# A change to a kernel

A Trainium2 kernel in raw Bass. Each change is traced through the code before it is run; then its result is given, and at the end why.

## The inputs

The reference program's inputs, by name, type and shape:

~~~text
L0_attn_hidden_states: float32 [4, 256, 512]
L0_attn_Wq: float32 [4096, 512]
L0_attn_Wk: float32 [1024, 512]
L0_attn_Wv: float32 [1024, 512]
L0_attn_Wo: float32 [512, 4096]
L0_attn_Wg: float32 [4096, 512]
L0_attn_Win: float32 [32, 512]
L0_attn_dt_bias: float32 [32]
L0_attn_A_log_bias: float32 [32]
L0_attn_gnorm_w: float32 [128]
L0_ffn_w_gate: float32 [1376, 512]
L0_ffn_w_up: float32 [1376, 512]
L0_ffn_w_down: float32 [512, 1376]
L0_c: float32 [4, 512]
L0_wmod: float32 [512, 3072]
~~~

## The kernel

This version passes the check below. Parts that the changes do not touch are left out, as marked.

~~~python
import math
from contextlib import ExitStack
import concourse.bass as bass
from concourse import mybir
ALU = mybir.AluOpType
ACT = mybir.ActivationFunctionType
F32 = mybir.dt.float32
F32R = mybir.dt.float32r
P = 128
B, L, HID = 4, 256, 512
H, KVH, D = 32, 8, 128
CHUNK = 128
# ... lines 13 to 15 left out
KT = HID // P
NT = B * L // P
CPB = L // CHUNK
IT = -(-INTER // P)
HALF = B * L // 2
assert CHUNK == P and D == P and CPB == 2 and HALF == 512 and GRP == 4 and NT == 8
C_ID, C_COST, C_SINT, C_COS, C_SIN, C_TRI, C_SEL, C_END = 0, 128, 384, 640, 896, 1152, 1280, 1288
LANE = 32
# ... lines 24 to 27 left out
W_ORDER = list(range(IT)) + list(range(FIRST_W))
FFN = [(i, it, half) for i, it in enumerate(W_ORDER)
       for half in ((0,) if i < FIRST_W else (1,) if i >= IT else (0, 1))]
LAST_OF = {i: max(e for e, f in enumerate(FFN) if f[0] == i) for i in range(len(W_ORDER))}
# ... lines 32 to 44 left out
SA, CA, GA, SB, CB, GB = range(6)
MODS = (SA, CA, GA, GB, SB, CB)
def split_hi(engine, hi, full):
    return engine.tensor_copy(hi, full)
def split_lo(engine, lo, full, hi):
    return engine.tensor_tensor(lo, full, hi.bitcast(F32), ALU.subtract)
def three_products(pe, out, w_hi, w_lo, x_hi, x_lo, first, last):
    pe.matmul(out, w_hi, x_hi, start=first, stop=False)
    pe.matmul(out, w_hi, x_lo, start=False, stop=False)
    return pe.matmul(out, w_lo, x_hi, start=False, stop=last)
def build(nc, x_in, cT_in, wmod_in, wq_in, wg_in, wkv_in, wo_in, win_in, rows_in, gnorm_in,
          wgu_in, wd_in, cst_in, out):
    modrow = nc.dram_tensor("modrow", (2, B * HID), F32, kind="Internal").ap()
    gT_dram = nc.dram_tensor("gT_dram", (H, B * L), F32, kind="Internal").ap()
    with ExitStack() as outer:
# ... lines 60 to 65 left out
        x1 = sb("x1", [P, NT, HID])
        hT_hi = sb("hT_hi", [P, KT, B * L], F32R, "right")
        hT_lo = sb("hT_lo", [P, KT, B * L], F32R, "right")
        tok = sb("tok", [P, NT, 3, H])
        modT = sb("modT", [P, 4, KT, B])
        gnorm = sb("gnorm", [P, 1])
        raw_pair = sb("raw_pair", [P, KT, 2 * P])
        norm_rows = [sb("stats", [P, NT, 6]), sb("mv", [P, NT, 2]), sb("var", [P, NT]),
                     sb("rstd", [P, NT])]
        ident = cst[:, C_ID:C_ID + P]
        layer(nc, outer, place, cst, x1, hT_hi, hT_lo, tok, modT, gnorm, ident, modrow, gT_dram,
              x_in, cT_in, wmod_in, wq_in, wg_in, wkv_in, wo_in, win_in, rows_in,
              gnorm_in, cst_in, wgu_in, wd_in, out, norm_rows, raw_pair)
class Norm:
    def __init__(self, ctx, nc, rows, x1, hT_hi, hT_lo, shift, scale, ident, banks, hf):
        def sem(name):
            return ctx.enter_context(nc.semaphore(name))
        self.nc, self.x1, self.hT_hi, self.hT_lo = nc, x1, hT_hi, hT_lo
        self.shift, self.scale, self.ident = shift, scale, ident
        self.stats, self.mv, self.var, self.rstd = rows
        self.hf, self.ps = hf, banks
        self.stats_done = sem("stats_done")
        self.mv_done = sem("mv_done")
        self.var_done = sem("var_done")
        self.lnvar_done = sem("lnvar_done")
        self.rstd_done = sem("rstd_done")
        self.xn_done = sem("xn_done")
# ... lines 93 to 99 stand in the diff
        dve.wait_ge(self.stats_done, t + 1)
        nc.vector.bn_aggr(self.mv[:, t], self.stats[:, t]).then_inc(self.mv_done, 1)
    def half(self, i):
        return slice(i * NT // 2, (i + 1) * NT // 2)
    def vector_var(self, dve, i):
        dve.wait_ge(self.mv_done, (i + 1) * NT // 2)
        self.nc.vector.tensor_scalar(self.var[:, self.half(i)], self.mv[:, self.half(i), 1], EPS, None,
                                     ALU.add).then_inc(self.var_done, 1)
# ... lines 108 to 119 left out
                .then_inc(self.xn_done, 1)
    def tensor_turn(self, pe, b):
        pe.wait_ge(self.xn_done, 2 * b + 2)
        for c in range(CPB):
            for k in range(KT):
                last = self.nc.tensor.transpose(self.ps[b][:, c, k * P:(k + 1) * P],
                                                self.x1[:, 2 * b + c, k * P:(k + 1) * P], self.ident)
        last.then_inc(self.turned, 1)
# ... lines 128 to 134 stand in the diff
                self.ps[b][:, :, k * P:(k + 1) * P], ACT.Identity,
                bias=self.shift[:, k, b:b + 1], scale=self.scale[:, k, b:b + 1])
        last.then_inc(self.hf_done, 1)
# ... lines 138 to 147 stand in the diff
    with ExitStack() as inner:
        def sb(name, shape, dt=F32, side=None):
            tensor = ctx.enter_context(nc.sbuf_tensor(name, shape, dt, side=side))
            place[name] = nc.sbuf_top if side else nc.sbuf_base - 4 * math.prod(shape[1:])
            return tensor
        def over(name, shape, dt, address):
            return nc.alloc_sbuf_tensor_at(name, shape, dt, offset=address)
        def sem(name):
            return ctx.enter_context(nc.semaphore(name))
# ... lines 157 to 167 left out
        scal = sb("scal", [P, NT, 3, GRP])
# ... lines 169 to 185 left out
        pairs = [ctx.enter_context(nc.psum_tensor(n, [P, 2, HALF], F32)) for n in ("ps_q_gt", "ps_kv_x", "ps_s_y", "ps_ss_o")]
        ps_q, ps_g, ps_kv, ps_x, ps_s, ps_y, ps_ss, ps_o = (pair[:, i] for pair in pairs for i in range(2))
        sel = sb("sel", [P, C_END - C_SEL])
        gate_mag, gate_T = (sb(n, [P, 2, B, KT]) for n in ("gate_mag", "gate_T"))
        silu_c = cross[:, 3].rearrange("p (k m) -> p k m", k=KT)
        win, win_hi = (w[:].rearrange("p (k h) -> p k h", k=KT) for w in (q_cos, sq_parts))
        win_lo = prob_hi
        rows = cross[:, 1, 0:2 * H].rearrange("p (r h) -> p r h", r=2)
        rate = cross[:, 1, 2 * H:3 * H]
        cT, sig_c = (cross[:, 2, i * KT * B:(i + 1) * KT * B] for i in range(2))
        z1, za, zs, zs2, zq, gdec = (
            raw_o[:, i // 2, i % 2 * NT * H:(i % 2 + 1) * NT * H].rearrange("p (t h) -> p t h", h=H)
            for i in range(6))
        zT = gT = [prob[0:H].rearrange("p h i -> p (h i)"), rms[0:H]]
        tri = cross[:, 0]
# ... lines 201 to 209 stand in the diff
        norm = Norm(ctx, nc, norm_rows, x1, hT_hi, hT_lo, modT[:, 0], modT[:, 1], ident,
                    [pairs[1], pairs[3], pairs[2], pairs[3]], hf)
        grow = raw_o
        x_again = [raw[:].rearrange("p k d -> p (k d)") for raw in (raw_q, raw_g)] \
            + [qT[:, 0, i] for i in range(GRP)] + [sg[:, 0, i] for i in range(2)]
        sq_whole = over("sq_whole", [P, HALF], F32, place["sq_sum"])
        w_hi, w_lo = (over(n, [P, 2, KT, 2 * P], F32R, place[at])
                      for n, at in (("wgu_hi", "wq_hi"), ("wgu_lo", "wq_lo")))
        raw_w = [raw_pair, over("raw_gu", [P, KT, 2 * P], F32, place["sg"] + 2 * TILE)]
        hf2 = over("hf2", [P, 2, KT, L], F32, place["wg_hi"])
# ... lines 220 to 230 left out
        for e, (i, it, half) in enumerate(FFN):
            a_hi[it, half] = over(f"a_hi{it}_{half}", [P, HALF], F32R, homes[2 * e])
            a_lo[it, half] = over(f"a_lo{it}_{half}", [P, HALF], F32R, homes[2 * e + 1])
        spare = homes[2 * len(FFN):]
        raw_d = [over(f"raw_d{i}", [P, HID], F32, at) for i, at in
                 enumerate(spare + [place["cst"] + 4 * C_COST + i * TILE for i in range(2)])]
# ... lines 237 to 241 left out
        for i in range(IT - D_FIRST):
            d_hi.append(hT_hi[:].rearrange("p k n -> p (k n)")[:, i * HID:(i + 1) * HID])
            d_lo.append(hT_lo[:].rearrange("p k n -> p (k n)")[:, i * HID:(i + 1) * HID])
        d_hi, d_lo = ([d if i >= D_FIRST else d[:] for i, d in enumerate(half)] for half in (d_hi, d_lo))
        res = [over(f"res{i}", [P, HID], F32, place[n] + D_FIRST * TILE)
               for i, n in enumerate(("wg_hi", "wg_lo"))]
        stats, mv, var, rstd = norm_rows
        cosT = cst[:, C_COST:C_COST + L].unsqueeze(1).broadcast_to([P, 2, L])
        sinT = cst[:, C_SINT:C_SINT + L].unsqueeze(1).broadcast_to([P, 2, L])
        cos_k = cst[:, C_COS:C_COS + L].rearrange("p (c d) -> p c d", c=CPB)
        sin_k = cst[:, C_SIN:C_SIN + L].rearrange("p (c d) -> p c d", c=CPB)
# ... lines 253 to 285 left out
        kT_done = sem("kT_done")
# ... lines 287 to 314 left out
        small_loaded = sem("small_loaded")
# ... lines 316 to 318 left out
        rows_ready = sem("rows_ready")
        rows_copied = sem("rows_copied")
        mod_turned = sem("mod_turned")
        modT_done = sem("modT_done")
        win_split = sem("win_split")
        rate_done = sem("rate_done")
        zT_ready = sem("zT_ready")
        zT_copied = sem("zT_copied")
# ... lines 327 to 330 left out
        gT_ready = sem("gT_ready")
        gT_copied = sem("gT_copied")
# ... lines 333 to 335 left out
        guard = sem("guard")
        gate_turned = sem("gate_turned")
        gate_copied = sem("gate_copied")
# ... lines 339 to 366 left out
        alo_done = sem("alo_done")
# ... lines 368 to 378 left out
        def group_slice(g, b, size):
            g = g + 1 if b == B - 1 else g
            return bass.ds(g * size, size)
        def groups(engine, step, between):
            with engine.Fori(0, KVH - 1) as g:
                for t in range(NT):
# ... lines 385 to 395 left out
        def down_bank(t):
            return (ps_s, ps_y)[t % 2]
        @block.sync
        def _(sp):
            def load_mod(m):
                sp.dma_start(wmod[m], wmod_in[m]).then_inc(mod_loaded[m], 16)
# ... lines 402 to 408 left out
            def load_kv(g):
                sp.dma_start(raw_kv[:], wkv_in[bass.ds(g, 1)].rearrange("o p k d -> (o p) k d"))\
                    .then_inc(kv_loaded, 16)
# ... lines 412 to 414 left out
            def load_dec(g, b):
                bn = (b + 1) % B
                src = gT_dram[group_slice(g, b, GRP), bn * L:(bn + 1) * L]
                sp.dma_start(dec[:, bn % 2].rearrange("p h c i -> p h (c i)"),
                             src.partition_broadcast(P)).then_inc(dec_loaded, 16)
            sp.dma_start(cT, cT_in).then_inc(c_loaded, 16)
            for half in range(2):
                a = half * NT // 2
                sp.dma_start(x1[:, a:a + NT // 2], x_in[a:a + NT // 2].rearrange("t p n -> p t n"))\
                    .then_inc(x_loaded[half], 16)
# ... lines 425 to 438 stand in the diff
            sp.wait_ge(norm.turned, B)
            load_mod(CB)
            load_head(0, 3)
            sp.wait_ge(rows_ready, KT * len(MODS))
            for half in range(2):
                a = half * NT // 2
                sp.dma_start(x1[:, a:a + NT // 2], wo_hi[:].bitcast(F32)).then_inc(zeros_done, 16)
            for i in range(2):
                sp.wait_ge(gT_copied, i + 1)
# ... lines 448 to 453 left out
            sp.wait_ge(gate_copied, 1)
            for i in range(2):
                sp.dma_start(modrow[i].rearrange("(m p) -> m p", p=P),
                             gate_rows[:, i * P:(i + 1) * P]).then_inc(rows_stored, 16)
            sp.wait_ge(rows_stored, 32)
            def step(g, t, project, next_batch, next_group):
# ... lines 460 to 468 left out
                if next_group and t == 2:
                    sp.wait_ge(kv_split, g + 1)
                    load_kv(g + 1)
# ... lines 472 to 498 left out
            sp.wait_ge(residual[1], NT - POOL_TILES)
# ... lines 500 to 511 left out
            for t in range(NT):
                sp.wait_ge(res_done, t + 1)
                sp.dma_start(out[t], res[t % 2][:]).then_inc(out_stored[t % 2], 16)
            for s in range(2):
                sp.wait_ge(out_stored[s], 16 * (NT // 2))
        @block.tensor
        def _(pe):
            def q_block(g, t, first=False):
                half, j = (t // 4 + 1) % 2, t % 4
                gw = g + 1 if t >= 4 else g
                pe.wait_ge(wh_split, gw * 4 + (j + 1))
                if not first:
                    pe.wait_ge(qcos_done, g * 8 + (t + 4))
                for k in range(KT):
                    cut = slice(half * HALF, (half + 1) * HALF)
                    last = three_products(nc.tensor, ps_q, wq_hi[:, j, k], wq_lo[:, j, k],
                                          hT_hi[:, k, cut], hT_lo[:, k, cut], k == 0, k == KT - 1)
                last.then_inc(q_ready, 1)
            def g_block(g, t, k_from, k_to, first=False):
# ... lines 531 to 533 left out
                for k in range(k_from, k_to):
                    cut = slice(half * HALF, (half + 1) * HALF)
                    last = three_products(nc.tensor, ps_g, wg_hi[:, j, k], wg_lo[:, j, k],
                                          hT_hi[:, k, cut], hT_lo[:, k, cut], k == 0, k == KT - 1)
                if k_to == KT:
                    last.then_inc(g_ready, 1)
            def kv_chunk(g, b, c):
                bn = (b + 1) % B
                cut = slice((bn * CPB + c) * P, (bn * CPB + c + 1) * P)
                for k in range(KT):
                    last = three_products(nc.tensor, ps_kv[:, c * 2 * D:(c + 1) * 2 * D],
                                          hT_hi[:, k, cut], hT_lo[:, k, cut],
                                          wkv_hi[:, k], wkv_lo[:, k], k == 0, k == KT - 1)
                if c == CPB - 1:
                    last.then_inc(kv_ready, 1)
            def kv_batch(g, b):
                gw = g + 1 if b == B - 1 else g
                pe.wait_ge(kv_split, gw + 1)
                if b >= 0:
                    pe.wait_ge(kT_done, g * 4 + (b + 1))
                for c in range(CPB):
                    kv_chunk(g, b, c)
            def k_turn(g, b):
                pe.wait_ge(kr_done, g * 4 + (b + 2))
                pe.wait_ge(v_done, g * 4 + (b + 2))
                for c in range(CPB):
                    last = nc.tensor.transpose(ps_kv[:, c * P:(c + 1) * P], kr[:, c], ident)
                last.then_inc(kt_ready, 1)
            def out_product(g, t):
# ... lines 563 to 566 left out
                for h in range(GRP):
                    if h == 2 and t <= 1:
                        pe.wait_ge(wo_late, g + (t + 1))
                    last = three_products(nc.tensor, ps_o, z_hi[:, h], z_lo[:, h],
                                          wo_hi[:, h], wo_lo[:, h], h == 0, h == GRP - 1)
                last.then_inc(o_ready, 1)
            def mod_rows(m):
                pe.wait_ge(mod_loaded[m], 16)
                for k in range(KT):
                    nc.tensor.matmul(ps_rows[m][k * LANE:(k + 1) * LANE], silu_c[:, k], wmod[m][:, k],
                                     start=True, stop=True).then_inc(rows_ready, 1)
            def mod_turn(slot):
                pe.wait_ge(rows_copied, slot + 1)
                part = mod_part[slot % 2]
                for k in range(KT):
                    last = nc.tensor.matmul(ps_modT[:, slot, k], part[:, k * P:(k + 1) * P], sel[:, 0:B],
                                            start=True, stop=True)
                last.then_inc(mod_turned, 1)
            def softplus_argument(i):
                for k in range(KT):
                    cut = slice(i * HALF, (i + 1) * HALF)
                    last = three_products(nc.tensor, ps_zT[i], win_hi[:, k], win_lo[:, k],
                                          hT_hi[:, k, cut], hT_lo[:, k, cut], k == 0, k == KT - 1)
                last.then_inc(zT_ready, 1)
# ... lines 591 to 597 stand in the diff
                for t in range(NT):
                    if t % 4 == 0:
                        pe.wait_ge(zT_copied, t // 4 + 1)
                    last = nc.tensor.transpose(ps_z[:, t], zT[t // 4][:, t % 4 * P:(t % 4 + 1) * P],
                                               ident[0:H, 0:H])
                last.then_inc(z_ready, 1)
            def cumulative():
                pe.wait_ge(chain, CHAIN_G)
                pe.wait_ge(small_loaded, 64)
                def turned(i):
                    for t in range(4 * i, 4 * i + 4):
                        last = nc.tensor.matmul(ps_gT[i][0:H, t % 4 * P:(t % 4 + 1) * P], gdec[:, t],
                                                tri, start=True, stop=True)
                    last.then_inc(gT_ready, 1)
# ... lines 612 to 614 left out
                    .then_inc(cum_ready, 1)
                turned(1)
            pe.wait_ge(siluc_done, 3)
            pe.wait_ge(sel_loaded, 16)
            mod_rows(SA)
            mod_turn(0)
            mod_rows(CA)
            pe.wait_ge(cst_loaded, 16)
# ... lines 623 to 661 stand in the diff
            pe.wait_ge(late_modT_done, 2)
            def scores(g, t):
                b, c, half = t // 2, t % 2, t // 4
                pe.wait_ge(kT_done, g * 4 + (b + 1))
                pe.wait_ge(rope_done, g * 8 + (4 * half + 4))
                nc.tensor.matmul(ps_s.rearrange("p (h i) -> p h i", h=GRP),
                                 kT[:, b % 2, c * P:(c + 1) * P], qT[:, half, :, rows_of(t)],
                                 start=True, stop=True).then_inc(s_ready, 1)
            def y_product(g, t):
                b, c = t // 2, t % 2
                if c == 1:
                    pe.wait_ge(cross_done, g * 4 + (b + 1))
                    nc.tensor.matmul(ps_y, v[:, b % 2], cross[:].rearrange("p h i -> p (h i)"),
# ... lines 675 to 678 left out
                nc.tensor.matmul(ps_y, v_hi[:, b % 2, c], p_hi, start=c == 0, stop=False)
                nc.tensor.matmul(ps_y, v_lo[:, b % 2, c], p_hi, start=False, stop=False)
                pe.wait_ge(plo_done, g * 8 + (t + 1))
                nc.tensor.matmul(ps_y, v_hi[:, b % 2, c], p_lo, start=False, stop=True)\
                    .then_inc(y_ready, 1)
            def cross_scores(g, t):
                b, half = t // 2, t // 4
                nc.tensor.matmul(ps_x.rearrange("p (h i) -> p h i", h=GRP),
# ... lines 687 to 693 left out
            def step(g, t, project, next_batch, next_group):
# ... lines 695 to 698 left out
                if project:
                    q_block(g, t)
# ... lines 701 to 716 left out
            def ln_turn(s):
# ... lines 718 to 721 left out
                bank = (pairs[0], pairs[0], pairs[1], ps_s.unsqueeze(1), ps_y.unsqueeze(1))[s]
                for c in range(count):
                    for k in range(KT):
                        last = nc.tensor.transpose(bank[:, c, k * P:(k + 1) * P],
                                                   xn2[:, (first + c) % 4, k * P:(k + 1) * P], ident)
                last.then_inc(turned2, 1)
            def ffn_gate(e):
                i, it, half = FFN[e]
# ... lines 730 to 739 left out
                ffn_product(ps_g, i % 2, half, 0).then_inc(gate_ready, 1)
            def ffn_up(e):
                i, it, half = FFN[e]
                if e > 0:
                    pe.wait_ge(prod_done, e)
                ffn_product(ps_q, i % 2, half, 1).then_inc(up_ready, 1)
            def ffn_product(bank, s, half, u):
                cut, cols = slice(half * HALF, (half + 1) * HALF), slice(u * P, (u + 1) * P)
                for k in range(KT):
                    last = three_products(nc.tensor, bank, w_hi[:, s, k, cols], w_lo[:, s, k, cols],
                                          hT_hi[:, k, cut], hT_lo[:, k, cut], k == 0, k == KT - 1)
                return last
            def down_product(t, k):
                cut = slice(t % 4 * P, t % 4 * P + P)
                last = three_products(nc.tensor, down_bank(t), a_hi[k, t // 4][:, cut], a_lo[k, t // 4][:, cut],
                                      d_hi[k], d_lo[k], k == 0, k == IT - 1)
                if k == IT - 1:
                    last.then_inc(down_ready, 1)
# ... lines 758 to 762 left out
            pe.wait_ge(kT_done, g * 4 + 3)
# ... lines 764 to 792 left out
            ffn_gate(1)
            out_product(g, 8)
            ffn_up(1)
            ln_turn(2)
            ln_turn(3)
            ffn_gate(2)
            ln_turn(4)
            ffn_up(2)
# ... lines 801 to 812 stand in the diff
        @block.scalar
        def _(act):
            def swap(g, t, first=False):
                act.wait_ge(q_ready, g * 8 + (t + 5))
                if not first:
                    act.wait_ge(rope_done, g * 8 + (t + 4))
                nc.scalar.activation(q_sin[0:64], ps_q[64:128, :], ACT.Copy)
                nc.scalar.activation(q_sin[64:128], ps_q[0:64, :], ACT.Copy).then_inc(swap_done, 1)
            def exp_gate(g, t):
                act.wait_ge(g_ready, g * 8 + (t + 5))
                nc.scalar.activation(sig[:], ps_g, ACT.Exp, scale=-1.0).then_inc(esig_done, 1)
# ... lines 824 to 834 left out
            def decays(g, t):
                bn, c = t // 2 % B, t % 2
# ... lines 837 to 839 left out
                for h in range(GRP):
                    cell = dec[:, bn % 2, h, c]
                    last = nc.scalar.activation(cell, cell, ACT.Exp,
                                                bias=scal[:, bn * CPB + c, 0, h:h + 1])
                last.then_inc(dec_done, 1)
            def copy_v(g, b):
                act.wait_ge(kv_ready, g * 4 + (b + 2))
                ps_v = ps_kv.rearrange("p (c d) -> p c d", c=CPB)[:, :, D:2 * D]
                nc.scalar.activation(v[:, (b + 1) % 2], ps_v[:, 0], ACT.Copy)
                nc.scalar.activation(v_hi[:, (b + 1) % 2], ps_v, ACT.Copy).then_inc(v_done, 1)
            def round_squares(g, t):
                act.wait_ge(sqsum_done, g * 8 + (t + 1))
                nc.scalar.activation(sq_parts[0:64], sq_sum[:], ACT.Copy).then_inc(sqhi_done, 1)
            def copy_kT(g, b):
                act.wait_ge(kt_ready, g * 4 + (b + 2))
                nc.scalar.activation(kT[:, (b + 1) % 2], ps_kv[:, 0:CPB * P], ACT.Copy)\
                    .then_inc(kT_done, 1)
            def copy_rows(n):
                act.wait_ge(rows_ready, KT * (n + 1))
                if n >= 2:
                    act.wait_ge(mod_turned, n - 1)
                nc.scalar.activation(mod_part[n % 2], ps_rows[MODS[n]], ACT.Copy).then_inc(rows_copied, 1)
            def split_head_hi(g, j):
                act.wait_ge(wh_loaded, g * 128 + 32 * (j + 1))
                nc.scalar.activation(wq_hi[:, j], raw_q[:], ACT.Copy)
                nc.scalar.activation(wg_hi[:, j], raw_g[:], ACT.Copy).then_inc(wh_hi_done, 1)
            def split_kv_hi(g):
                act.wait_ge(kv_loaded, g * 16 + 16)
                nc.scalar.activation(wkv_hi[:], raw_kv[:], ACT.Copy).then_inc(kv_hi_done, 1)
            def copy_zT(i):
                act.wait_ge(zT_ready, i + 1)
                nc.scalar.activation(zT[i], ps_zT[i][0:H], ACT.Copy).then_inc(zT_copied, 1)
            def copy_gT(i):
                act.wait_ge(gT_ready, i + 1)
                nc.scalar.activation(gT[i], ps_gT[i][0:H], ACT.Copy).then_inc(gT_copied, 1)
# ... lines 875 to 877 left out
            act.dma_start(tri, cst_in[:, C_TRI:C_SEL]).then_inc(small_loaded, 16)
            act.dma_start(win, win_in).then_inc(small_loaded, 16)
            act.dma_start(rows, rows_in.partition_broadcast(P)).then_inc(small_loaded, 16)
            act.dma_start(gnorm[:], gnorm_in).then_inc(small_loaded, 16)
            act.wait_ge(c_loaded, 16)
            nc.scalar.activation(sig_c, cT, ACT.Exp, scale=-1.0).then_inc(sigc_done, 1)
            copy_rows(0)
            norm.scalar_rstd(act, 0)
# ... lines 886 to 901 stand in the diff
            norm.scalar_modulate(act, 3)
            swap(0, -4, True)
            split_head_hi(0, 2)
            exp_gate(0, -4)
# ... lines 906 to 920 stand in the diff
            sigmoid(0, -2)
            copy_gT(0)
            act.wait_ge(cum_ready, 1)
            nc.scalar.activation(tok[:, :, 0], ps_z, ACT.Copy, scale=-1.0).then_inc(exp_done, 1)
            copy_gT(1)
# ... lines 926 to 935 stand in the diff
            act.wait_ge(zeros_done, 32)
            act.wait_ge(gT_stored, 32)
            act.wait_ge(ones_done, 1)
            def squares(g, t):
                act.wait_ge(y_ready, g * 8 + (t + 1))
                nc.scalar.activation(sq_sum[:], ps_y[0:64], ACT.Square)
                nc.scalar.activation(sq_top[:], ps_y[64:128], ACT.Square).then_inc(sq_done, 1)
            def inverse_rms(g, t):
# ... lines 944 to 948 left out
            def split_o_hi(g):
                act.wait_ge(o_ready, g * 8 + 1)
                act.wait_ge(wo_loaded, g * 16 + 16)
                nc.scalar.activation(wo_hi[:, 0:2], raw_o[:, 0:2], ACT.Copy).then_inc(wo_hi_done, 1)
            def split_late_o_hi(g):
                nc.scalar.activation(wo_hi[:, 2:4], raw_o[:, 2:4], ACT.Copy).then_inc(wo_late_hi, 1)
            def split_prob_hi(g, t):
                act.wait_ge(prob_done, g * 8 + (t + 1))
                nc.scalar.activation(prob_hi[:], prob[:], ACT.Copy).then_inc(phi_done, 1)
            def split_z_hi(g, t):
                act.wait_ge(z_done, g * 8 + (t + 1))
                nc.scalar.activation(z_hi[:], z[:], ACT.Copy).then_inc(zhi_done, 1)
            def step(g, t, project, next_batch, next_group):
# ... lines 962 to 966 left out
                if next_group and t == GRP + 1:
                    split_kv_hi(g + 1)
# ... lines 969 to 989 left out
            def squares_whole(g, t):
                act.wait_ge(y_ready, g * 8 + (t + 1))
                act.wait_ge(ss_ready, g * 8 + t)
                nc.scalar.activation(sq_whole[:], ps_y, ACT.Square).then_inc(sq_done, 1)
            def split_w_hi(i):
# ... lines 995 to 997 left out
                nc.scalar.activation(w_hi[:, i % 2], raw_w[i % 2][:], ACT.Copy).then_inc(whi_done, 1)
# ... lines 999 to 1005 left out
            def ln_modulate(s):
# ... lines 1007 to 1011 left out
                bank = (pairs[0], pairs[0], pairs[1], ps_s.unsqueeze(1), ps_y.unsqueeze(1))[s]
                for k in range(KT):
                    last = nc.scalar.activation(
# ... lines 1015 to 1017 left out
                last.then_inc(hf2_done, 1)
            def ffn_exp(e):
                act.wait_ge(gate_ready, e + 1)
                if e >= 2:
                    act.wait_ge(alo_done, e - 1)
                nc.scalar.activation(prod[e % 2], ps_g, ACT.Exp, scale=-1.0).then_inc(fexp_done, 1)
# ... lines 1024 to 1028 left out
            def ffn_silu(e):
                act.wait_ge(gate_ready, e + 1)
                act.wait_ge(alo_done, e - 1)
                nc.scalar.activation(prod[e % 2], ps_g, ACT.Silu).then_inc(gate_used, 1)
            def ffn_hi(e):
                i, it, half = FFN[e]
                act.wait_ge(prod_done, e + 1)
                nc.scalar.activation(a_hi[it, half][:], prod[e % 2], ACT.Copy).then_inc(ahi_done, 1)
            def split_d_hi(k):
                act.wait_ge(d_loaded[0 if k < D_AT_ONCE else 1 + (k - D_AT_ONCE) // 2],
                            16 * D_AT_ONCE if k < D_AT_ONCE else 32)
                nc.scalar.activation(d_hi[k], raw_d[k][:] if k < D_AT_ONCE else raw_d[k], ACT.Copy)\
# ... lines 1041 to 1091 left out
            for e in range(EARLY_E, len(FFN)):
                i, it, half = FFN[e]
# ... lines 1094 to 1097 left out
                if e == len(FFN) - 4:
                    for k in range(D_FIRST):
                        split_d_hi(k)
            act.wait_ge(up_ready, len(FFN))
# ... lines 1102 to 1104 left out
        def _(dve):
            def split_head_lo_g(g, j):
                dve.wait_ge(wh_hi_done, g * 4 + (j + 1))
                split_lo(nc.vector, wg_lo[:, j], raw_g[:], wg_hi[:, j])
            def split_head_lo_q(g, j):
                split_lo(nc.vector, wq_lo[:, j], raw_q[:], wq_hi[:, j]).then_inc(wh_split, 1)
# ... lines 1111 to 1113 left out
            def split_kv_lo(g):
                dve.wait_ge(kv_hi_done, g + 1)
                split_lo(nc.vector, wkv_lo[:], raw_kv[:], wkv_hi[:]).then_inc(kv_split, 1)
            def split_o_lo(g):
                dve.wait_ge(wo_hi_done, g + 1)
                split_lo(nc.vector, wo_lo[:, 0:2], raw_o[:, 0:2], wo_hi[:, 0:2]).then_inc(wo_split, 1)
            def copy_scalars(g, b, first=False):
                t0 = (b + 1) % B * CPB
# ... lines 1122 to 1126 left out
            def split_v_lo(g, b):
                bn = (b + 1) % B
                dve.wait_ge(v_done, g * 4 + (b + 2))
                ps_v = ps_kv.rearrange("p (c d) -> p c d", c=CPB)[:, :, D:2 * D]
                split_lo(nc.vector, v_lo[:, bn % 2], ps_v, v_hi[:, bn % 2]).then_inc(vlo_done, 1)
            def rotate_k(g, b, t=0):
                ps_k = ps_kv.rearrange("p (c d) -> p c d", c=CPB)
                dve.wait_ge(v_done, g * 4 + (b + 2))
                if b >= 0:
                    dve.wait_ge(rope_done, g * 8 + min(t + 4, NT))
# ... lines 1137 to 1144 left out
            def rotate_q_cos(g, t):
# ... lines 1146 to 1148 left out
                nc.vector.tensor_tensor(q_cos[:].rearrange("p (b i) -> p b i", b=2),
                                        ps_q.rearrange("p (b i) -> p b i", b=2), cosT, ALU.mult)\
# ... lines 1151 to 1160 left out
            def gate(g, t):
                half, j = (t // 4 + 1) % 2, t % 4
                dve.wait_ge(sig_done, g * 8 + (t + 5))
                nc.vector.scalar_tensor_tensor(sg[:, half, j], ps_g, gnorm[:], sig[:],
                                               ALU.mult, ALU.mult).then_inc(sg_done, 1)
            def add_out(g, t):
                dve.wait_ge(o_ready, g * 8 + (t + 1))
                nc.vector.tensor_tensor(x1[:, (t - 1) % NT], x1[:, (t - 1) % NT], ps_o, ALU.add)\
                    .then_inc(sums_done, 1)
            def softplus_before_exp():
                dve.wait_ge(z_ready, 1)
                nc.vector.tensor_tensor(z1, ps_z, rows[:, 0].unsqueeze(1).broadcast_to([P, NT, H]),
# ... lines 1173 to 1196 left out
            def decay_rates():
# ... lines 1198 to 1204 left out
                nc.vector.scalar_tensor_tensor(gdec, tok[:, :, 1], -1.0,
                                               rate.unsqueeze(1).broadcast_to([P, NT, H]),
# ... lines 1207 to 1221 left out
            def late_modT(slot, offset):
                dve.wait_ge(mod_turned, len(MODS))
                nc.vector.tensor_scalar(modT[:, slot - 2], ps_modT[:, slot], offset, None, ALU.add)\
                    .then_inc(late_modT_done, 1)
            def guard_gates():
                raw = ps_modT[:, 2:4].rearrange("p m k b -> p m b k")
# ... lines 1228 to 1234 left out
                nc.vector.scalar_tensor_tensor(gate_T[:], gate_mag[:], 0.25, gate_T[:], ALU.max, ALU.mult)\
                    .then_inc(guard, 1)
            dve.wait_ge(sigc_done, 1)
            nc.vector.tensor_scalar(sig_c, sig_c, 1.0, None, ALU.add).then_inc(siluc_done, 1)
            dve.wait_ge(siluc_done, 1)
            nc.vector.reciprocal(sig_c, sig_c).then_inc(siluc_done, 1)
            dve.wait_ge(siluc_done, 2)
            dve.wait_ge(silu_zero, 1)
# ... lines 1243 to 1267 stand in the diff
            dve.wait_ge(win_split, 2)
            split_v_lo(0, -1)
            rotate_k(0, -1)
            norm.vector_split_hi(dve, 2)
            norm.vector_split_hi(dve, 3)
            rotate_q_cos(0, -4)
            split_head_lo(0, 2)
            cap(0, -4)
# ... lines 1276 to 1282 left out
            gate(0, -3)
            softplus_series(1)
            rotate_q_add(0, -3)
            decay_rates()
            split_head_lo(0, 3)
            guard_gates()
            rotate_q_cos(0, -2)
            rotate_q_add(0, -2)
# ... lines 1291 to 1303 stand in the diff
                tile = t % NT
                dve.wait_ge(s_ready, g * 8 + (t + 1))
                dve.wait_ge(dec_done, g * 8 + (t + 1))
                for h in range(GRP):
                    last = nc.vector.scalar_tensor_tensor(
                        prob[:, h], ps_s[:, h * P:(h + 1) * P], scal[:, tile, 1, h:h + 1],
                        dec[:, tile // 2 % 2, h, tile % 2], ALU.mult, ALU.mult)
                last.then_inc(prob_done, 1)
            def cross_probabilities(g, t):
# ... lines 1313 to 1315 left out
                for h in range(GRP):
                    last = nc.vector.scalar_tensor_tensor(
                        cross[:, h], ps_x[:, h * P:(h + 1) * P], scal[:, t, 2, h:h + 1],
                        expg[:, h], ALU.mult, ALU.mult)
                last.then_inc(cross_done, 1)
# ... lines 1321 to 1323 left out
            def gated_y(g, t):
# ... lines 1325 to 1327 left out
                nc.vector.tensor_tensor(z[:], ps_y.rearrange("p (h i) -> p h i", h=GRP),
                                        sg[:, half, :, rows_of(t)], ALU.mult).then_inc(zz_done, 1)
                dve.wait_ge(sqhi_done, g * 8 + (t + 1))
                split_lo(nc.vector, sq_parts[64:128], sq_sum[:], sq_parts[0:64]).then_inc(sqlo_done, 1)
            def split_prob_lo(g, t, tail=False):
                if tail:
                    dve.wait_ge(prob_done, g * 8 + (t + 1))
                    split_hi(nc.vector, prob_hi[:], prob[:]).then_inc(phi_done, 1)
                dve.wait_ge(phi_done, g * 8 + (t + 1))
                split_lo(nc.vector, prob_lo[:], prob[:], prob_hi[:]).then_inc(plo_done, 1)
# ... lines 1338 to 1342 left out
            def split_z_lo(g, t):
                dve.wait_ge(zhi_done, g * 8 + (t + 2))
                split_lo(nc.vector, z_lo[:], z[:], z_hi[:]).then_inc(zlo_done, 1)
            def step(g, t, project, next_batch, next_group):
# ... lines 1347 to 1362 left out
                if keys:
                    split_kv_lo(g + 1)
# ... lines 1365 to 1376 left out
            def gate_y(g, t):
# ... lines 1378 to 1380 left out
                nc.vector.tensor_tensor(z[:], ps_y.rearrange("p (h i) -> p h i", h=GRP),
# ... lines 1382 to 1390 left out
            def dve_residual(t):
                n = t - POOL_TILES
                dve.wait_ge(sums_done, KVH * NT - (NT - 1) + t + 1)
# ... lines 1394 to 1411 left out
            def ln_hi(s):
                at, full = ln_cut(s)
                dve.wait_ge(hf2_done, s + 1)
                if s >= 2:
                    dve.wait_ge(kv_ready, KVH * B)
                split_hi(nc.vector, hT_hi[:, :, at], full).then_inc(hi2_done, 1)
            def ln_lo(s):
                at, full = ln_cut(s)
                dve.wait_ge(hi2_done, s + 1)
                split_lo(nc.vector, hT_lo[:, :, at], full, hT_hi[:, :, at]).then_inc(lo2_done[1], 1)
            def split_w_lo(i):
                dve.wait_ge(whi_done, i + 1)
                split_lo(nc.vector, w_lo[:, i % 2], raw_w[i % 2][:], w_hi[:, i % 2]).then_inc(wlo_done[1], 1)
# ... lines 1425 to 1428 left out
            def ffn_gated(e):
                dve.wait_ge(fsig_done, e + 1)
                nc.vector.tensor_tensor(prod[e % 2], ps_g, prod[e % 2], ALU.mult).then_inc(gate_used, 1)
            def ffn_prod(e):
                dve.wait_ge(gate_used, e + 1)
                dve.wait_ge(up_ready, e + 1)
                nc.vector.tensor_tensor(prod[e % 2], ps_q, prod[e % 2], ALU.mult).then_inc(prod_done, 1)
            def ffn_lo(e):
                i, it, half = FFN[e]
                dve.wait_ge(ahi_done, e + 1)
                split_lo(nc.vector, a_lo[it, half][:], prod[e % 2], a_hi[it, half][:]).then_inc(alo_done, 1)
            def split_d_lo(k):
                dve.wait_ge(dhi_done, k + 1)
                split_lo(nc.vector, d_lo[k], raw_d[k][:] if k < D_AT_ONCE else raw_d[k], d_hi[k])\
# ... lines 1443 to 1522 left out
            for e in range(EARLY_E, len(FFN)):
                i, it, half = FFN[e]
# ... lines 1525 to 1528 left out
                if e == len(FFN) - 4:
# ... lines 1530 to 1534 left out
            for t in range(NT):
# ... lines 1536 to 1543 left out
        def _(pool):
# ... lines 1545 to 1550 left out
            def split_late_o(g):
                pool.wait_ge(wo_late_hi, g + 1)
                split_lo(nc.gpsimd, wo_lo[:, 2:4], raw_o[:, 2:4], wo_hi[:, 2:4]).then_inc(wo_late, 1)
# ... lines 1554 to 1558 left out
            nc.gpsimd.memset(eps_col[:], EPS)
            nc.gpsimd.memset(future[:], 0.0).then_inc(future_done, 1)
            nc.gpsimd.memset(ones[:].bitcast(F32), 1.0).then_inc(ones_done, 1)
            nc.gpsimd.memset(wo_hi[:].bitcast(F32), 0.0)
            nc.gpsimd.memset(wo_lo[:, 0:2].bitcast(F32), 0.0).then_inc(wo_split, 1)
            nc.gpsimd.memset(wo_lo[:, 2:4].bitcast(F32), 0.0).then_inc(wo_late, 1)
            nc.gpsimd.memset(z_hi[:].bitcast(F32), 0.0).then_inc(zhi_done, 1)
            nc.gpsimd.memset(z_lo[:].bitcast(F32), 0.0).then_inc(zlo_done, 1)
            pool.wait_ge(future_done, 1)
# ... lines 1568 to 1574 stand in the diff
                rotate_q_sin(0, t)
            def step(g, t, project, next_batch, next_group):
                b, c = t // 2, t % 2
                if project:
                    rotate_q_sin(g, t)
                if t == 0:
                    split_late_o(g)
                if c == 0 and next_batch:
                    mask(g, b)
            def residual_tile(t):
                pool.wait_ge(sums_done, KVH * NT - (NT - 1) + t + 1)
# ... lines 1586 to 1588 left out
            def split_w_lo(i):
                pool.wait_ge(whi_done, i + 1)
                split_lo(nc.gpsimd, w_lo[:, i % 2], raw_w[i % 2][:], w_hi[:, i % 2]).then_inc(wlo_done[0], 1)
            def ln_lo(s):
# ... lines 1593 to 1595 left out
                split_lo(nc.gpsimd, hT_lo[:, :, at], full, hT_hi[:, :, at]).then_inc(lo2_done[0], 1)
# ... lines 1597 to 1609 left out
def constants():
# ... lines 1611 to 1613 left out
    cst[:, C_SEL:C_SEL + B] = np.tile(np.eye(LANE)[:, 0:B], (P // LANE, 1))
    cst[:, C_TRI:C_TRI + P] = np.triu(np.ones((P, P)))
    inv = (np.float32(1.0) / np.float32(10000.0) ** (np.arange(0, D, 2, dtype=np.float32) / np.float32(D)))
    ang = np.arange(L, dtype=np.float32)[:, None] * inv.astype(np.float32)
    cos = np.concatenate([np.cos(ang)] * 2, axis=1).astype(np.float32)
    sin = np.concatenate([-np.sin(ang), np.sin(ang)], axis=1).astype(np.float32)
    cst[:, C_COST:C_COST + L] = cos.T
    cst[:, C_SINT:C_SINT + L] = sin.T
    cst[:, C_COS:C_COS + L] = cos.reshape(CPB, P, D).transpose(1, 0, 2).reshape(P, L)
    cst[:, C_SIN:C_SIN + L] = sin.reshape(CPB, P, D).transpose(1, 0, 2).reshape(P, L)
    return cst
def kernel(L0_attn_hidden_states, L0_attn_Wq, L0_attn_Wk, L0_attn_Wv, L0_attn_Wo, L0_attn_Wg,
# ... lines 1626 to 1638 left out
    arrays = {
        "x_in": f(L0_attn_hidden_states).reshape(NT, P, HID),
        "cT_in": f(L0_c).reshape(B, KT, P).transpose(2, 1, 0).reshape(P, KT * B),
# ... lines 1642 to 1658 left out
    out = nc.dram_tensor("out", (NT, P, HID), F32, kind="ExternalOutput").ap()
    build(nc, out=out, **args)
    r = run_bass_kernel_spmd(nc, [arrays], core_ids=[0])
    return r.results[0]["out"].reshape(B, L, HID)
~~~

## The check

Each version is built for the chip and then run in the instruction-level simulator with its race detector on. The run must end, and the outputs must be finite and agree with the reference within bounds. A version can fail by a data race, a semaphore race, a deadlock, NaN or inf, wrong values, a read of memory that it has not written, or a refusal by the build. The simulator fills memory that was never written with NaN and refuses most reads of bytes that still belong to an earlier tile.

## Change 1, to the kernel above

~~~diff
--- before.py
+++ after.py
@@ -93,7 +93,7 @@
         self.turned = sem("turned")
         self.hf_done = sem("hf_done")
         self.hi_done = sem("hi_done")
-        self.lo_done = sem("lo_done")
+        self.lo_done = [sem(f"lo_done_{n}") for n in ("dve", "pool")]
     def vector_stats(self, dve, t):
         nc = self.nc
         nc.vector.bn_stats(self.stats[:, t], self.x1[:, t]).then_inc(self.stats_done, 1)
@@ -128,7 +128,7 @@
     def scalar_modulate(self, act, b):
         act.wait_ge(self.turned, b + 1)
         if b >= 2:
-            act.wait_ge(self.lo_done, b - 1)
+            act.wait_ge(self.lo_done[0], b - 1)
         for k in range(KT):
             last = self.nc.scalar.activation(
                 self.hf[:, b % 2, k].rearrange("p (c i) -> p c i", c=CPB),
@@ -138,10 +138,14 @@
     def vector_split_hi(self, dve, b):
         dve.wait_ge(self.hf_done, b + 1)
         split_hi(self.nc.vector, self.hT_hi[:, :, b * L:(b + 1) * L], self.hf[:, b % 2]).then_inc(self.hi_done, 1)
+    def vector_split_lo(self, dve, b):
+        hi, lo = self.hT_hi[:, :, b * L:(b + 1) * L], self.hT_lo[:, :, b * L:(b + 1) * L]
+        dve.wait_ge(self.hi_done, b + 1)
+        split_lo(self.nc.vector, lo, self.hf[:, b % 2], hi).then_inc(self.lo_done[0], 1)
     def pool_split_lo(self, pool, b):
         hi, lo = self.hT_hi[:, :, b * L:(b + 1) * L], self.hT_lo[:, :, b * L:(b + 1) * L]
         pool.wait_ge(self.hi_done, b + 1)
-        split_lo(self.nc.gpsimd, lo, self.hf[:, b % 2], hi).then_inc(self.lo_done, 1)
+        split_lo(self.nc.gpsimd, lo, self.hf[:, b % 2], hi).then_inc(self.lo_done[1], 1)
 def layer(nc, ctx, place, cst, x1, hT_hi, hT_lo, tok, modT, gnorm, ident, modrow, gT_dram,
           x_in, cT_in, wmod_in, wq_in, wg_in, wkv_in, wo_in, win_in, rows_in,
           gnorm_in, cst_in, wgu_in, wd_in, out, norm_rows, raw_pair):
@@ -201,9 +205,9 @@
         hf = dec[:].rearrange("p s h c i -> p s h (c i)")
         gate_rows = dec[0:B * KT, 1, 0].rearrange("p c i -> p (c i)")
         wmod = {SA: qT[:, 1], CA: sg[:, 1], SB: x1[:, 0:4], CB: x1[:, 4:8], GA: qT[:, 1], GB: sg[:, 1]}
-        ps_rows = {SA: ps_q, CA: ps_g, SB: ps_kv, CB: ps_y, GA: ps_kv, GB: ps_y}
+        ps_rows = {SA: ps_q, CA: ps_g, SB: ps_kv, CB: ps_kv, GA: ps_q, GB: ps_g}
         mod_part = [part[:].rearrange("p h i -> p (h i)") for part in (z, expg)]
-        ps_modT = ps_s[:, 0:6 * KT * B].rearrange("p (m k b) -> p m k b", m=6, k=KT)
+        ps_modT = ps_y[:, 0:6 * KT * B].rearrange("p (m k b) -> p m k b", m=6, k=KT)
         ps_z, ps_glast = (ps_o[:, i * NT * H:(i + 1) * NT * H].rearrange("p (t h) -> p t h", h=H)
                           for i in range(2))
         ps_zT = ps_gT = [ps_x, ps_ss]
@@ -425,14 +429,14 @@
                 if half == 0:
                     load_mod(SA)
                     load_mod(CA)
+            load_kv(0)
             load_head(0, 0, True)
-            load_kv(0)
             sp.wait_ge(rows_ready, KT)
             load_mod(GA)
+            sp.wait_ge(rows_ready, 2 * KT)
+            load_mod(GB)
             sp.dma_start(cst[:, C_COST:C_TRI], cst_in[:, C_COST:C_TRI]).then_inc(tables_loaded, 16)
             load_head(0, 1)
-            sp.wait_ge(rows_ready, 2 * KT)
-            load_mod(GB)
             sp.wait_ge(norm.turned, B // 2)
             load_mod(SB)
             load_head(0, 2)
@@ -591,7 +595,7 @@
             def gate_turn():
                 pe.wait_ge(guard, GUARD_END)
                 for i in range(2):
-                    last = nc.tensor.transpose(ps_y[0:B * KT, i * P:(i + 1) * P],
+                    last = nc.tensor.transpose(ps_x[0:B * KT, i * P:(i + 1) * P],
                                                gate_T[:, i].rearrange("p b k -> p (b k)"), ident)
                 last.then_inc(gate_turned, 1)
             def softplus_turn():
@@ -623,39 +627,42 @@
             norm.tensor_turn(pe, 0)
             mod_turn(1)
             norm.tensor_turn(pe, 1)
-            pe.wait_ge(norm.lo_done, 1)
+            mod_rows(GA)
+            pe.wait_ge(norm.lo_done[0], 1)
             kv_batch(0, -1)
+            mod_rows(GB)
+            pe.wait_ge(win_split, 2)
+            pe.wait_ge(norm.lo_done[0], 2)
+            softplus_argument(0)
             pe.wait_ge(modT_done, 2)
             norm.tensor_turn(pe, 2)
-            pe.wait_ge(win_split, 2)
-            pe.wait_ge(norm.lo_done, 2)
-            softplus_argument(0)
+            pe.wait_ge(rows_copied, 4)
             pe.wait_ge(norm.hf_done, 2)
             norm.tensor_turn(pe, 3)
             q_block(0, -4, True)
             g_block(0, -4, 0, KT, True)
             k_turn(0, -1)
             pe.wait_ge(norm.hf_done, B)
-            pe.wait_ge(norm.lo_done, B)
+            pe.wait_ge(norm.lo_done[1], B // 2)
             softplus_argument(1)
-            pe.wait_ge(kT_done, 1)
-            mod_rows(GA)
+            mod_turn(2)
+            mod_turn(3)
             softplus_turn()
             g_block(0, -3, 0, KT)
-            mod_rows(GB)
+            pe.wait_ge(kT_done, 1)
+            mod_rows(SB)
             q_block(0, -3)
-            mod_turn(2)
-            mod_turn(3)
-            mod_rows(SB)
+            pe.wait_ge(rows_copied, 5)
             mod_rows(CB)
             q_block(0, -2)
             g_block(0, -2, 0, KT)
             pe.wait_ge(ones_done, 1)
             cumulative()
+            q_block(0, -1)
             pe.wait_ge(guard, 2)
             mod_turn(4)
             mod_turn(5)
-            q_block(0, -1)
+            pe.wait_ge(gT_copied, 1)
             gate_turn()
             g_block(0, -1, 0, KT)
             pe.wait_ge(gate_copied, 1)
@@ -801,12 +808,14 @@
             for e in range(EARLY_E, len(FFN)):
                 ffn_gate(e)
                 ffn_up(e)
-            pe.wait_ge(alo_done, len(FFN))
+            pe.wait_ge(alo_done, max(e for e, f in enumerate(FFN) if f[2] == 0) + 1)
             for k in range(IT):
                 pe.wait_ge(dlo_done, k + 1)
                 down_product(0, k)
                 down_product(1, k)
             for t in range(2, NT):
+                if t == NT // 2:
+                    pe.wait_ge(alo_done, len(FFN))
                 pe.wait_ge(res_scaled, t - 1)
                 for k in range(IT):
                     down_product(t, k)
@@ -886,16 +895,18 @@
             copy_rows(1)
             act.wait_ge(small_loaded, 64)
             nc.scalar.activation(rate, rows[:, 1], ACT.Exp).then_inc(rate_done, 1)
+            split_kv_hi(0)
             act.wait_ge(mod_turned, 2)
             nc.scalar.activation(modT[:, 0], ps_modT[:, 0], ACT.Copy).then_inc(modT_done, 1)
             nc.scalar.activation(modT[:, 1], ps_modT[:, 1], ACT.Identity, bias=1.0).then_inc(modT_done, 1)
             act.wait_ge(modT_done, 2)
             norm.scalar_modulate(act, 0)
             split_head_hi(0, 0)
-            split_kv_hi(0)
             norm.scalar_modulate(act, 1)
+            copy_rows(2)
             norm.scalar_rstd(act, 1)
             split_head_hi(0, 1)
+            copy_rows(3)
             copy_v(0, -1)
             norm.scalar_modulate(act, 2)
             copy_zT(0)
@@ -906,15 +917,13 @@
             copy_kT(0, -1)
             sigmoid(0, -4)
             copy_zT(1)
-            copy_rows(2)
             act.wait_ge(chain, CHAIN_ABS)
             nc.scalar.activation(za, za, ACT.Exp, scale=-1.0).then_inc(exp_done, 1)
             exp_gate(0, -3)
-            copy_rows(3)
+            copy_rows(4)
             split_head_hi(0, 3)
             swap(0, -3)
             sigmoid(0, -3)
-            copy_rows(4)
             copy_rows(5)
             swap(0, -2)
             exp_gate(0, -2)
@@ -926,10 +935,10 @@
             act.wait_ge(chain, CHAIN_DIFF)
             nc.scalar.activation(zs, zs, ACT.Exp).then_inc(exp_done, 1)
             swap(0, -1)
-            act.wait_ge(gate_turned, 1)
-            nc.scalar.activation(gate_rows, ps_y[0:B * KT, 0:2 * P], ACT.Copy).then_inc(gate_copied, 1)
             act.wait_ge(mod_turned, len(MODS))
             exp_g(0, -1)
+            act.wait_ge(gate_turned, 1)
+            nc.scalar.activation(gate_rows, ps_x[0:B * KT, 0:2 * P], ACT.Copy).then_inc(gate_copied, 1)
             exp_gate(0, -1)
             decays(0, 0)
             sigmoid(0, -1)
@@ -1243,25 +1252,27 @@
             nc.vector.tensor_tensor(silu_c[:, :, 0:B], sig_c.rearrange("p (k b) -> p k b", k=KT),
                                     cT.rearrange("p (k b) -> p k b", k=KT), ALU.mult)\
                 .then_inc(siluc_done, 1)
-            dve.wait_ge(small_loaded, 64)
-            split_hi(nc.vector, win_hi, win).then_inc(win_split, 1)
-            dve.wait_ge(win_split, 1)
-            split_lo(nc.vector, win_lo[:], win, win_hi).then_inc(win_split, 1)
             dve.wait_ge(x_loaded[0], 16)
             for t in range(4):
                 norm.vector_stats(dve, t)
             norm.vector_var(dve, 0)
             norm.vector_normalise(dve, 0)
+            dve.wait_ge(small_loaded, 64)
+            split_hi(nc.vector, win_hi, win).then_inc(win_split, 1)
+            dve.wait_ge(win_split, 1)
+            split_lo(nc.vector, win_lo[:], win, win_hi).then_inc(win_split, 1)
             dve.wait_ge(x_loaded[1], 16)
             norm.vector_stats(dve, 4)
             norm.vector_stats(dve, 5)
+            split_kv_lo(0)
             norm.vector_stats(dve, 6)
             norm.vector_split_hi(dve, 0)
+            norm.vector_split_lo(dve, 0)
             norm.vector_stats(dve, 7)
             norm.vector_var(dve, 1)
+            norm.vector_split_hi(dve, 1)
+            norm.vector_split_lo(dve, 1)
             split_head_lo(0, 0)
-            split_kv_lo(0)
-            norm.vector_split_hi(dve, 1)
             norm.vector_normalise(dve, 1)
             split_head_lo(0, 1)
             dve.wait_ge(tables_loaded, 16)
@@ -1291,13 +1302,13 @@
             cap(0, -2)
             gate(0, -2)
             chunk_end()
-            late_modT(4, 0.0)
-            late_modT(5, 1.0)
             state_weight()
             copy_scalars(0, -1, True)
             rotate_q_cos(0, -1)
             first_mask()
             rotate_q_add(0, -1)
+            late_modT(4, 0.0)
+            late_modT(5, 1.0)
             cap(0, -1)
             dve.wait_ge(zeros_done, 32)
             def probabilities(g, t):
@@ -1568,7 +1579,7 @@
             nc.gpsimd.affine_select(out=future[:], in_=future[:], compare_op=ALU.is_ge, fill=MASKED,
                                     base=0, pattern=[[1, CHUNK]], channel_multiplier=-1)\
                 .then_inc(future_done, 1)
-            for b in range(B):
+            for b in range(B // 2, B):
                 norm.pool_split_lo(pool, b)
             pool.wait_ge(tables_loaded, 16)
             for t in range(-4, 0):
~~~

### Trace

1. Diff in order.
- `lo_done` becomes two semaphores, `[0]` (DVE) and `[1]` (Pool). `scalar_modulate` waits on `[0]`. `vector_split_lo` is new.
- `ps_rows`: CB to `ps_kv`, GA to `ps_q`, GB to `ps_g`. `ps_modT` moves from `ps_s` to `ps_y`.
- SP: `load_kv(0)` goes before `load_head(0, 0, True)`, and GB's load before the tables.
- `gate_turn` writes `ps_x`, not `ps_y`.
- PE: GA and GB rows, `softplus_argument(0)`, `mod_turn(2..5)` and `q_block(0, -1)` move. New waits are `rows_copied` 4 and 5, `gT_copied` 1 and `lo_done[1]` 2.
- PE tail: `alo_done` is waited in two parts.
- ACT: `split_kv_hi(0)` and `copy_rows(2..4)` are earlier; the gate copy is after `exp_g`.
- DVE: the win split is later, lo splits 0 and 1 are added, `split_kv_lo(0)` is earlier, `late_modT` is later.
- Pool splits b = 2, 3 only.

2. Are the `lo_done` counts right? DVE raises `[0]` to 1, then 2, for b = 0, 1. Pool raises `[1]` to 1, 2 for b = 2, 3. `scalar_modulate(2)` waits `[0] >= 1`, which frees `hf` slot 0; `scalar_modulate(3)` waits `[0] >= 2`, which frees slot 1. Each lo split waits `hi_done, b + 1`, so the hi read of the slot is also over. `kv_batch(0, -1)` reads batch 0 after `[0]` = 1. `softplus_argument(0)` reads batches 0 and 1 after 2. `softplus_argument(1)` waits `[1] >= B // 2` = 2, covering batches 2 and 3. One engine increments each semaphore, so no wait can be met by a mixture.

3. Is `vector_split_lo` legal? It is DVE `tensor_tensor` over SBUF with fp32 bitcast, the form used elsewhere. Its same-engine read of hi carries the semaphore that the Trainium skill's VectorE page asks for.

4. `ps_q` and `ps_g`. SA rows are copied before `mod_turn(0)` passes `rows_copied >= 1`; CA rows before `mod_turn(1)` passes 2. `mod_rows(GA)` and `mod_rows(GB)` follow both, so neither write meets an unread value. The next writers are `q_block(0, -4, True)` and `g_block(0, -4, ...)`, after `pe.wait_ge(rows_copied, 4)`. ACT's reads 3 and 4 are finished there.

5. `ps_kv`. SB is written after `kT_done` 1. DVE's k and v reads come before `kr_done`, which `k_turn` awaited. CB overwrites the same bank: `pe.wait_ge(rows_copied, 5)` stands directly before it and `copy_rows(4)` is the fifth copy. The sixth copy is covered by `mod_turn(5)`, which waits `rows_copied` 6 before the later work.

6. `ps_y` is now `ps_modT`. The norm banks are `[pairs[1], pairs[3], pairs[2], pairs[3]]`, so `tensor_turn(2)` overwrites `ps_s` and `ps_y`. Could it destroy slots 0 and 1 before ACT reads them? `pe.wait_ge(modT_done, 2)` stands before it. Slots 2 and 3 are written after `hf_done` 4, when `scalar_modulate(2)` has read the bank. Between `mod_turn(3)` and `mod_turn(4)` PE writes ps_o, ps_g, ps_kv, ps_q, ps_x and ps_ss, never ps_y. So `guard_gates` reads without a same-bank PE write, and `guard` 2 precedes slots 4 and 5, as before. How `guard` counts lies in omitted lines. `late_modT_done` 2 precedes the first `scores` and `y_product`.

7. `ps_x`. `tensor_turn(0)` is read by `scalar_modulate(0)`; `softplus_argument(0)` waits `lo_done[0]` 2, which implies `hf_done` 2. zT is copied before `softplus_turn`. gT[0] is in `ps_x` and `gT_copied` 1 precedes `gate_turn`. The later `cross_scores` comes after `gate_copied` 1. The ps_x hazard that the move could create is therefore closed.

8. Row buffers and weights. `copy_rows(2)` needs `mod_turned` 1, `copy_rows(3)` 2, `copy_rows(4)` 3, `copy_rows(5)` 4. PE performs turns 2 and 3 before SB rows. Rows run SA, CA, GA, GB, SB, CB, matching `MODS` and counts 4, 8, ..., 24. GA reuses `qT[:, 1]` after `rows_ready` 4, GB reuses `sg[:, 1]` after 8. `rotate_q_add`/`gate` at t = -4..-1 use half 0, so slot 1 is untouched.

9. Early deadlock, run by hand. SP issues kv and head 0, then GA and GB as rows reach 4 and 8. ACT: `copy_rows(1)`, kv hi (already requested), modT, modulate 0, head 0 hi, modulate 1. `tensor_turn(1)` depends only on xn 4. DVE: kv lo, hi/lo 0, hi/lo 1, then head 0 lo. PE: GA, kv batch, GB, argument 0. ACT's `copy_rows(2)` needs GA; `copy_rows(3)` needs GB, which needs `kv_split` 1 and lo 1, and DVE gives both without ACT's later work. DVE's `vector_normalise(1)` needs rstd(1), placed before `copy_rows(3)`. Then xn 6 frees `tensor_turn(2)`. The order closes.

10. Does PE stall at `softplus_argument(0)` because the win split moved? It is in DVE before kv lo, and `small_loaded` 64 comes from ACT's own early DMAs. The moved split reads and writes q_cos, sq_parts and prob_hi, whose visible later users come much later.

11. Middle cycle. `mod_rows(SB)` needs `kT_done` 1: ACT's `copy_kT` precedes `copy_zT(1)`. ACT `copy_rows(4)` waits for SB, which PE issues after `g_block(0, -3)`. That needs the earlier sigmoid and gate, not rows. PE's `rows_copied` 5 needs only `exp_gate(0, -3)` before it. `split_head_hi(0, 3)` needs load 3, sent after `turned` 4; no dependency on CB rows.

12. Late cycle. DVE now reaches `rotate_q_cos(0, -1)` before `late_modT`. PE's `q_block(0, -1)` also moved ahead of `mod_turn(4)`, needing `qcos_done` 3 and `wh_split` 4, both earlier on DVE. ACT `swap(0, -1)` needs only that block and `rope_done` 3. `late_modT` then waits 6 turns, which need `guard` 2, earlier on DVE.

13. `exp_g` now precedes the gate copy. Could it need a dec load that SP sends after `gate_copied`? SP lines 448 to 453 are omitted. After `gate_copied` the printed lines hold only row stores before `step`, so the first dec load is not in that gap. `expg` is also `mod_part[1]`, and `mod_turned` 6 still precedes `exp_g`. `gate_rows` is dec slot 1, whereas `decays(0, 0)` uses slot 0.

14. Tail. Tiles 0..3 use `a_*[k, 0]`. The last half-0 entry is (IT-1, 0), and in-order `alo_done` e+1 covers all before it. Tiles 4..7 wait `len(FFN)` at `t == NT // 2` = 4. Down banks are ps_s/ps_y; the FFN uses ps_g/ps_q. `d_hi` over hT is still guarded by ACT's `up_ready` wait.

15. One semaphore more is created; the total cannot be formed from the printed lines. No visible fault remains. The riskiest access is CB's write over `ps_kv`, closed by `pe.wait_ge(rows_copied, 5)`; next is `gate_turn` in `ps_x`, closed by `gT_copied` 1. The forecast is a pass, with residual risk in the omitted waits.

Verdict before the run: it passes the check (chance of passing: 86 in 100).

### Result

The version passed the check.

## Why change 1 passed

A near version failed with a data race:

~~~text
PsumBankConflict: PSUM bank conflict (core 0): PE WRITE(ps_kv_x) and the earlier Activation READ(ps_kv_x) both use PSUM bank 3, partitions 0-31, and nothing orders them: the earlier instruction is Activation instruction #67 and engine PE is only synchronized with Activation instructions through #63.
Prior Instruction I-2777 : ACT Activation wait:S[gT_ready]>=1 out=[dt.float32@prob_set:[[512, 32], [1, 512]]] in=[dt.float32@ps_kv_x_set+512:[[1024, 32], [1, 512]], 0, 1, 0] func=ActivationFunctionType.Copy  update:S[gT_copied]++1
[cut]
~~~

From that version to this one:

~~~diff
--- before.py
+++ after.py
@@ -663,5 +663,5 @@
             mod_turn(4)
             mod_turn(5)
-            pe.wait_ge(zT_copied, 1)
+            pe.wait_ge(gT_copied, 1)
             gate_turn()
             g_block(0, -1, 0, KT)
~~~

The easiest place to break is the move of `gate_turn` from `ps_y` to `ps_x`. The move is needed because `ps_modT` now lives in `ps_y`. But `ps_zT = ps_gT = [ps_x, ps_ss]`, so after `tensor_turn(0)` and before `gate_turn` `ps_x` has two successive users that ACT must drain: zT[0], then gT[0], which `cumulative()` writes later. `pe.wait_ge(gT_copied, 1)` directly before `gate_turn()` makes PE wait for the second, `copy_gT(0)`.

The near version waited for `zT_copied` instead. `softplus_turn` had already waited for that value, so the wait added nothing. The message names the missing edge: ACT reads 32 partitions of `ps_kv_x` at +512 with `update:S[gT_copied]++1` (instruction #67), PE writes the same bank 3, and PE is synchronized only through #63. The waits of `mod_turn(4)` and `mod_turn(5)` reach no further than `copy_rows(5)`, which ACT issues before `copy_gT(0)`.

The rule comes from the message and the Trainium skill's PSUM page: two engines on one bank and 32-partition quadrant need an order. In the kernel before the change, `gate_turn` wrote `ps_y`, so this pair did not share a bank.

The other reused banks also hold: `rows_copied` 4 before `ps_q` and `ps_g`, `rows_copied` 5 before CB in `ps_kv`, and `modT_done` 2 before `tensor_turn(2)`.

The trace in hindsight. The forecast was right. Step 7 decided it: it places gT[0] in `ps_x` and names `gT_copied` 1 as the line before `gate_turn`. Step 15 ranked that access second, after CB in `ps_kv`, which step 5 closed.

Step 11 is false in "PE's `rows_copied` 5 needs only `exp_gate(0, -3)` before it": `copy_rows(4)` also waits `rows_ready` 20 and `mod_turned` 3. PE issues both earlier, so the conclusion stands.

Steps 6, 11 and 13 leaned on omitted lines for the `guard` counts, the waits of `g_block`, and the first `dec` load. The pass settles these doubts for the simulator, as well as the possible deadlocks in steps 9, 11 and 12 and the semaphore total in step 15. A chip run is not run.

To carry over. When a PSUM product moves to a bank that several tensors share in turn, wait for the copy of the bank's last occupant, not an earlier one whose semaphore has already been passed.
